# A change to a kernel

A Trainium2 kernel in Tile for eight cores. Each change is traced through the code before it is run; then its result is given, and at the end why.

## The inputs

From the reference program:

~~~python
kernel_name = 'mk_decoder_postln_d1_seqx_r4_8a495b'
~~~

The reference program's inputs, by name, type and shape, before any split over the cores:

~~~text
x: bfloat16 [4, 512, 256]
ctx_1024: bfloat16 [4, 1601, 256]
L0_attn_in_proj_w: bfloat16 [768, 256]
L0_attn_in_proj_b: bfloat16 [768]
L0_attn_out_proj_w: bfloat16 [256, 512]
L0_attn_out_proj_b: bfloat16 [256]
L0_attn_dyn_w: bfloat16 [240, 256]
L0_attn_dyn_b: bfloat16 [240]
L0_xattn_w_q: bfloat16 [256, 1024]
L0_xattn_w_kv: bfloat16 [256, 2048]
L0_xattn_w_out: bfloat16 [1024, 256]
L0_xattn_b_out: bfloat16 [256]
L0_ffn_Wg: bfloat16 [256, 8]
L0_ffn_W1: bfloat16 [8, 256, 512]
L0_ffn_b1: bfloat16 [8, 512]
L0_ffn_W2: bfloat16 [8, 512, 256]
L0_ffn_b2: bfloat16 [8, 256]
~~~

## The kernel

This version passes the check below.

~~~python
import concourse.bass as bass
import concourse.tile as tile
from concourse import mybir
from concourse.masks import make_identity
from concourse.kernels.custom_comms.mesh import tile_mesh_allgather_device
F32 = mybir.dt.float32
BF = mybir.dt.bfloat16
AF = mybir.ActivationFunctionType
ALU = mybir.AluOpType
AX = mybir.AxisListType
PSUM = bass.MemoryType.PSUM
EPS = 1e-5
L_MIN = 1e-15
L_MAX = 1e15
NK = 1601
NKT = 13
GROUPS = [[0, 1], [2, 3]]
UNITS = [(0, 0), (0, 1), (1, 1), (1, 0)]
ORDER = [(q, o, g) for q in range(2) for o, g in ((0, 0), (1, 0), (1, 1), (0, 1))]
ALL = [list(range(8))]
def input_shard_spec():
    return {
        "x": (None, "hbm", None),
        "ctx_1024": (("core_a", "core_b"), None, None),
    }
def kernel(tc, ins, outs):
    nc = tc.nc
    with (
        tc.tile_pool(name="const", bufs=1) as cp,
        tc.tile_pool(name="work", bufs=2) as wp,
        tc.tile_pool(name="pt", bufs=5) as pp,
        tc.tile_pool(name="ht", bufs=4) as hp_,
        tc.tile_pool(name="psS", bufs=2, space=PSUM) as psS,
        tc.tile_pool(name="psO", bufs=1, space=PSUM) as psO,
        tc.tile_pool(name="psM", bufs=2, space=PSUM) as psM,
    ):
        with tc.manual_schedule(engines={mybir.EngineType.PE, mybir.EngineType.SP, mybir.EngineType.Pool}):
            body(tc, nc, ins, outs, cp, wp, pp, hp_, psS, psO, psM)
def body(tc, nc, ins, outs, cp, wp, pp, hp_, psS, psO, psM):
    out = outs[0]
    x = ins["x"]
    ctx = ins["ctx_1024"]
    act = nc.scalar.copy
    dve = nc.vector.tensor_copy
    ident = cp.tile([128, 128], BF, name="ident")
    make_identity(nc, ident[:])
    ones0 = cp.tile([128, 128], BF, name="ones0")
    nc.vector.memset(ones0[:], 0.0)
    nc.vector.memset(ones0[0:1, :], 1.0)
    wsrc = cp.tile([128, 512], BF, name="wsrc")
    nc.vector.memset(wsrc[:], 0.0)
    brow = cp.tile([128, 1584], BF, name="brow")
    nc.vector.memset(brow[:], 0.0)
    epst = cp.tile([128, 1], F32, name="epst")
    nc.vector.memset(epst[:], EPS)
    p_pool = nc.gpsimd.partition_id()
    xT = cp.tile([128, 2, 1024], BF, name="xT")
    xTo = cp.tile([128, 2, 256], BF, name="xTo")
    xo = cp.tile([128, 2, 256], BF, name="xo")
    wiT = cp.tile([128, 2, 768], BF, name="wiT")
    dyT = cp.tile([128, 2, 304], BF, name="dyT")
    woT = cp.tile([128, 4, 256], BF, name="woT")
    cT = cp.tile([128, 2, 1616], BF, name="cT")
    dysel = cp.tile([64, 256], BF, name="dysel")
    clast = cp.tile([1, 256], BF, name="clast")
    wo = cp.tile([128, 2, 512], BF, name="wo")
    wop = cp.tile([128, 2, 512], BF, name="wop")
    bvp = cp.tile([128, 2], BF, name="bvp")
    wkv = cp.tile([128, 2, 1024], BF, name="wkv")
    wq = cp.tile([128, 2, 512], BF, name="wq")
    wout = cp.tile([128, 8, 256], BF, name="wout")
    wg = cp.tile([128, 2, 8], BF, name="wg")
    w1 = cp.tile([128, 2, 8, 512], BF, name="w1")
    w2 = cp.tile([128, 4, 8, 256], BF, name="w2")
    b1n = cp.tile([32, 128], BF, name="b1n")
    b2 = cp.tile([128, 256], BF, name="b2")
    dw = ins["L0_attn_dyn_w"]
    db = ins["L0_attn_dyn_b"]
    bi = ins["L0_attn_in_proj_b"]
    p_act = nc.scalar.partition_id()
    t_act = p_act // 2
    h_act = p_act % 2
    wkvv = ins["L0_xattn_w_kv"][:, :].rearrange("(k p) (a h c) -> p k a h c", p=128, a=2, h=2)
    for k in range(2):
        nc.scalar.dma_start(wkv[:, k, 0:512], wkvv[:, k, 0, bass.ds(h_act, 1), :])
    nc.scalar.dma_start(xo[:], x[bass.ds(t_act, 1), :, :].rearrange("o (q p) c -> p (o q) c", p=128))
    nc.sync.dma_start_transpose(cT[:, :, 0:1600], ctx[0, 0:1600, :])
    nc.sync.dma_start_transpose(wiT[:], ins["L0_attn_in_proj_w"][:, :])
    nc.sync.dma_start_transpose(xT[:], x[:, :, :].flatten_outer_dims())
    nc.scalar.dma_start(dysel[:], dw[:, :].rearrange("(h k) c -> h k c", k=15)[:, bass.ds(7 - t_act, 4), :])
    nc.scalar.dma_start(brow[0:1, 0:768], bi[:].unsqueeze(0))
    nc.scalar.dma_start(brow[0:1, 768:1008], db[:].unsqueeze(0))
    nc.scalar.dma_start(
        brow[0:1, 1008:1072].rearrange("p (h k) -> p h k", k=4),
        db[:].rearrange("(h k) -> h k", k=15)[:, bass.ds(7 - t_act, 4)].unsqueeze(0),
    )
    nc.sync.dma_start_transpose(dyT[:, :, 0:240], dw[:, :])
    nc.scalar.dma_start(bvp[:], bi[512:768].rearrange("(c p) -> p c", p=128))
    for k in range(2):
        nc.scalar.dma_start(wkv[:, k, 512:1024], wkvv[:, k, 1, bass.ds(h_act, 1), :])
    nc.scalar.dma_start(wo[:], ins["L0_attn_out_proj_w"][:, :].rearrange("(a p) c -> p a c", p=128))
    nc.scalar.preload_act_table_set("natural_log_exp_and_others")
    nc.sync.dma_start(clast[:], ctx[0, 1600:1601, :])
    nc.sync.dma_start(brow[0:1, 1072:1328], ins["L0_attn_out_proj_b"][:].unsqueeze(0))
    nc.sync.dma_start(brow[0:1, 1328:1584], ins["L0_xattn_b_out"][:].unsqueeze(0))
    h_sp = nc.sync.partition_id() % 2
    wqv = ins["L0_xattn_w_q"][:, :].rearrange("(k p) (h c) -> p k h c", p=128, h=2)
    for k in range(2):
        nc.sync.dma_start(wq[:, k, :], wqv[:, k, bass.ds(h_sp, 1), :])
    woutv = ins["L0_xattn_w_out"][:, :].rearrange("(g k p) c -> p g k c", p=128, g=2)
    nc.sync.dma_start(wout[:, 0:4, :], woutv[:, bass.ds(h_sp, 1), :, :].rearrange("p g k c -> p (g k) c"))
    nc.sync.dma_start(wout[:, 4:8, :], woutv[:, bass.ds(1 - h_sp, 1), :, :].rearrange("p g k c -> p (g k) c"))
    for a in range(2):
        for g in range(2):
            nc.gpsimd.tensor_copy(
                wop[:, a, g * 256 : (g + 1) * 256].rearrange("p (d h) -> p d h", h=16),
                wo[:, a, g * 256 : (g + 1) * 256].rearrange("p (h d) -> p d h", d=16),
            )
    iota8 = cp.tile([128, 8], F32, name="iota8")
    nc.gpsimd.iota(iota8[:], pattern=[[1, 8]], base=0, channel_multiplier=0, allow_small_or_imprecise_dtypes=True)
    vaug = cp.tile([128, NKT, 8, 65], BF, name="vaug")
    nc.gpsimd.memset(vaug[:, 12], 0.0)
    nc.gpsimd.memset(vaug[:, :, :, 64:65], 1.0)
    PR = []
    for i in range(2):
        t = cp.tile([128, 512], BF, name=f"PR{i}")
        nc.gpsimd.memset(t[:], 0.0)
        PR.append(t)
    nc.gpsimd.memset(b2[:], 0.0)
    def ffn_loads():
        nc.sync.dma_start(wg[:], ins["L0_ffn_Wg"][:, :].rearrange("(k p) c -> p k c", p=128))
        nc.sync.dma_start(b1n[:], ins["L0_ffn_b1"][:, :].rearrange("e (k p) -> (e k) p", p=128))
        nc.sync.dma_start(b2[0:8, :], ins["L0_ffn_b2"][:, :])
        for e in range(0, 8, 2):
            for i in range(2):
                nc.sync.dma_start(w1[:, :, e + i, :], ins["L0_ffn_W1"][e + i].rearrange("(k p) h -> p k h", p=128))
            for i in range(2):
                nc.sync.dma_start(w2[:, :, e + i, :], ins["L0_ffn_W2"][e + i].rearrange("(k p) d -> p k d", p=128))
    ffn_loads()
    def transpose(o, i):
        nc.tensor.transpose(o, i, ident[0 : i.shape[0], 0 : i.shape[0]])
    def mtile():
        return psM.tile([128, 512], F32, name="m")
    def mtileb():
        return psM.tile([128, 1024], BF, name="m")
    mm = nc.tensor.matmul
    def warm(n, w=512):
        ps = mtile()
        for i in range(n):
            mm(ps[:, 0:w], ones0[:], wsrc[:, 0:w], start=True, stop=True)
    vTo = cp.tile([128, 2, 256], BF, name="vTo")
    bvf = cp.tile([128, 2], F32, name="bvf")
    lg = [cp.tile([128, 19, 16], F32, name=f"lg{q}") for q in range(2)]
    qd = [cp.tile([128, 16, 16], BF, name=f"qd{q}") for q in range(2)]
    kvd = [cp.tile([128, 4, 2, 16, 16], BF, name=f"kvd{q}") for q in range(2)]
    W = [cp.tile([128, 2, 4, 16], BF, name=f"W{q}") for q in range(2)]
    prods = {}
    x1 = [cp.tile([128, 256], F32, name=f"x1_{q}") for q in range(2)]
    x1T = {(q, o): cp.tile([128, 256], BF, name=f"x1T{q}{o}") for q in range(2) for o in range(2)}
    QT = {u: cp.tile([128, 4, 128], BF, name=f"QT{u[0]}{u[1]}") for u in UNITS}
    KT = cp.tile([128, 4, NK], BF, name="KT")
    On = {u: cp.tile([128, 2, 260], BF, name=f"On{u[0]}{u[1]}") for u in UNITS}
    OT = [cp.tile([128, 8, 128], BF, name=f"OT{q}") for q in range(2)]
    rx = [cp.tile([128, 8, 256], BF, name=f"rx{q}") for q in range(2)]
    rO = [[cp.tile([128, 8, 260], BF, name=f"rO{q}{g}") for g in range(2)] for q in range(2)]
    rY = rx
    Op = [cp.tile([128, 2, 260], BF, name=f"Op{q}") for q in range(2)]
    def exchange(dst, src):
        tile_mesh_allgather_device(tc, dst[:], src, "R p f -> S p R f", replica_groups=ALL)
    def partner(r):
        return r[:].rearrange("p (a b) f -> p a b f", b=2)[:, bass.ds(p_pool // 2, 1), bass.ds(1 - p_pool % 2, 1), :]
    def x1_ex(q):
        exchange(rx[q], x1T[q, 0][:])
        nc.gpsimd.tensor_copy(x1T[q, 1][:].rearrange("p (a b f) -> p a b f", a=1, b=1), partner(rx[q]))
    def O_ex(q, g):
        exchange(rO[q][g], On[q, 1][:, g, :])
        nc.gpsimd.tensor_copy(Op[q][:, g, :].rearrange("p (a b f) -> p a b f", a=1, b=1), partner(rO[q][g]))
    def prep1():
        pst = mtileb()
        for k in range(2):
            for pt in range(2):
                transpose(pst[:, (k * 2 + pt) * 128 : (k * 2 + pt + 1) * 128], xo[:, pt, k * 128 : (k + 1) * 128])
        dve(xTo[:], pst[:, 0:512].rearrange("p (k c) -> p k c", k=2))
    def prep2():
        pst = mtileb()
        for k in range(2):
            transpose(pst[:, k * 64 : (k + 1) * 64], dysel[:, k * 128 : (k + 1) * 128])
        dve(dyT[:, :, 240:304], pst[:, 0:128].rearrange("p (k c) -> p k c", k=2))
        dve(bvf[:], bvp[:])
    def prep3():
        pst = mtileb()
        for c in range(4):
            for a in range(2):
                transpose(pst[:, c * 256 + a * 128 : c * 256 + (a + 1) * 128], wop[:, a, c * 128 : (c + 1) * 128])
        dve(woT[:], pst[:].rearrange("p (c e) -> p c e", c=4))
    def prep4():
        pst = mtileb()
        for k in range(2):
            transpose(pst[:, 2 * k : 2 * k + 1], clast[:, k * 128 : (k + 1) * 128])
        dve(cT[:, :, 1600:1601], pst[:, 0:4].rearrange("p (k c) -> p k c", k=2)[:, :, 0:1])
    def vproj_own():
        ps = mtile()
        for c in range(2):
            for k in range(2):
                mm(ps[:, c * 256 : (c + 1) * 256], wiT[:, k, 512 + c * 128 : 640 + c * 128], xTo[:, k, :], start=(c == 0 and k == 0), stop=(k == 1), skip_group_check=True)
        for c in range(2):
            nc.vector.tensor_scalar(vTo[:, c, :], ps[:, c * 256 : (c + 1) * 256], bvf[:, c : c + 1], None, op0=ALU.add)
    def a_q(q, eng):
        ps = mtile()
        for k in range(2):
            mm(ps[:, 0:256], xTo[:, k, q * 128 : (q + 1) * 128], wiT[:, k, 0:256], start=(k == 0), stop=False)
        mm(ps[:, 0:256], ones0[:], brow[:, 0:256], start=False, stop=True)
        eng(qd[q][:].rearrange("p d h -> p h d"), ps[:, 0:256].rearrange("p (h d) -> p h d", d=16))
    def a_kv(q, s, eng):
        ps = mtile()
        mm(ps[:, 256:512], ones0[:], brow[:, 512:768], start=True, stop=False, skip_group_check=True)
        for k in range(2):
            mm(ps[:], xT[:, k, s * 256 + q * 128 : s * 256 + (q + 1) * 128], wiT[:, k, 256:768], start=False, stop=(k == 1), skip_group_check=True)
        eng(kvd[q][:, s].rearrange("p a d h -> p a h d"), ps[:].rearrange("p (a h d) -> p a h d", a=2, d=16))
    def a_lg(q, eng):
        ps = mtile()
        for k in range(2):
            mm(ps[:, 0:304], vTo[:, k, q * 128 : (q + 1) * 128], dyT[:, k, :], start=(k == 0), stop=False)
        mm(ps[:, 0:304], ones0[:], brow[:, 768:1072], start=False, stop=True)
        eng(lg[q][:, 0:15, :].rearrange("p k h -> p h k"), ps[:, 0:240].rearrange("p (h k) -> p h k", k=15))
        eng(lg[q][:, 15:19, :].rearrange("p k h -> p h k"), ps[:, 240:304].rearrange("p (h k) -> p h k", k=4))
    def a_conv_softmax(q):
        l = lg[q]
        mx = wp.tile([128, 16], F32, name="mx")
        nc.vector.tensor_reduce(mx[:], l[:, 0:15, :].rearrange("p k h -> p h k"), axis=AX.X, op=ALU.max)
        nc.vector.tensor_sub(l[:], l[:], mx[:].unsqueeze(1).to_broadcast([128, 19, 16]))
        nc.scalar.activation(l[:], l[:], AF.Exp)
        zc = wp.tile([128, 16], F32, name="zc")
        nc.vector.tensor_reduce(zc[:], l[:, 0:15, :].rearrange("p k h -> p h k"), axis=AX.X, op=ALU.add)
        nc.vector.reciprocal(zc[:], zc[:])
        nc.vector.tensor_mul(W[q][:, 1], l[:, 15:19, :], zc[:].unsqueeze(1).to_broadcast([128, 4, 16]))
    def a_attn(q):
        prod = wp.tile([128, 4, 256], BF, name="prod")
        sc = wp.tile([128, 4, 16], F32, name="sc")
        nc.vector.tensor_mul(
            prod[:],
            kvd[q][:, :, 0].rearrange("p s d h -> p s (d h)"),
            qd[q][:].rearrange("p d h -> p (d h)").unsqueeze(1).to_broadcast([128, 4, 256]),
        )
        nc.vector.tensor_reduce(sc[:], prod[:].rearrange("p s (d h) -> p s h d", h=16), axis=AX.X, op=ALU.add)
        ma = wp.tile([128, 16], F32, name="ma")
        nc.vector.tensor_reduce(ma[:], sc[:].rearrange("p s h -> p h s"), axis=AX.X, op=ALU.max)
        nc.vector.tensor_sub(sc[:], sc[:], ma[:].unsqueeze(1).to_broadcast([128, 4, 16]))
        nc.scalar.activation(sc[:], sc[:], AF.Exp, scale=0.25)
        za = wp.tile([128, 16], F32, name="za")
        nc.vector.tensor_reduce(za[:], sc[:].rearrange("p s h -> p h s"), axis=AX.X, op=ALU.add)
        nc.vector.reciprocal(za[:], za[:])
        nc.vector.tensor_mul(W[q][:, 0], sc[:], za[:].unsqueeze(1).to_broadcast([128, 4, 16]))
    def a_prod(q, g):
        prod = wp.tile([128, 4, 16, 16], BF, name=f"prod2_{g}")
        nc.vector.tensor_mul(prod[:], kvd[q][:, :, 1], W[q][:, g].unsqueeze(2).to_broadcast([128, 4, 16, 16]))
        prods[q, g] = prod
    catT = [cp.tile([128, 4, 128], BF, name=f"catT{q}") for q in range(2)]
    def a_sum(q, g, eng):
        ps = mtile()
        prod = prods[q, g]
        for c in range(2):
            for s in range(4):
                mm(
                    ps[:, c * 128 : (c + 1) * 128],
                    prod[:, s, c * 8 : (c + 1) * 8, :].rearrange("p d h -> p (d h)"),
                    ident[:],
                    start=(c == 0 and s == 0), stop=(s == 3), skip_group_check=True,
                )
        eng(catT[q][:, g * 2 : g * 2 + 2, :], ps[:, 0:256].rearrange("p (c t) -> p c t", c=2))
    def layernorm(y, outs_):
        st = wp.tile([128, 6], F32, name="st")
        mv = wp.tile([128, 2], F32, name="mv")
        rs = wp.tile([128, 1], F32, name="rs")
        nc.vector.bn_stats(st[:], y)
        nc.vector.bn_aggr(mv[:], st[:])
        nc.scalar.activation(rs[:], mv[:, 1:2], AF.Ln, bias=epst[:])
        nc.scalar.activation(rs[:], rs[:], AF.Exp, scale=-0.5)
        for o in outs_:
            nc.vector.tensor_scalar(o, y, mv[:, 0:1], rs[:], op0=ALU.subtract, op1=ALU.mult)
    def a_out(q):
        ps = mtile()
        for c in range(4):
            mm(ps[:, 0:256], catT[q][:, c, :], woT[:, c, :], start=(c == 0), stop=False)
        mm(ps[:, 0:256], ones0[:], brow[:, 1072:1328], start=False, stop=True)
        y = wp.tile([128, 256], F32, name="y1")
        xb = wp.tile([128, 256], BF, name="x1b")
        nc.vector.tensor_add(y[:], ps[:, 0:256], xo[:, q])
        layernorm(y[:], [xb[:], x1[q][:]])
        return xb
    def to_T(dst, src):
        pst = mtileb()
        for k in range(2):
            transpose(pst[:, k * 128 : (k + 1) * 128], src[:, k * 128 : (k + 1) * 128])
        dve(dst, pst[:, 0:256])
    def qproj(u):
        ps = mtile()
        for i in range(4):
            for k in range(2):
                mm(ps[:, i * 128 : (i + 1) * 128], wq[:, k, i * 128 : (i + 1) * 128], x1T[u][:, k * 128 : (k + 1) * 128], start=(i == 0 and k == 0), stop=(k == 1), skip_group_check=True)
        dve(QT[u][:], ps[:].rearrange("p (h t) -> p h t", h=4))
    def kproj(hp, b, eng):
        ps = psS.tile([128, 2, 512], F32, name="s")
        n = 0
        for j in range(2):
            c0 = b * 1024 + j * 512
            m = min(512, NK - c0)
            n += m
            for k in range(2):
                mm(ps[:, j, 0:m], wkv[:, k, hp * 128 : (hp + 1) * 128], cT[:, k, c0 : c0 + m], start=(k == 0), stop=(k == 1))
        eng(KT[:, hp, b * 1024 : b * 1024 + n], ps[:].rearrange("p j c -> p (j c)")[:, 0:n])
    def kproj1(hp, c0):
        n = min(512, NK - c0)
        ps = mtile()
        for k in range(2):
            mm(ps[:, 0:n], wkv[:, k, hp * 128 : (hp + 1) * 128], cT[:, k, c0 : c0 + n], start=(k == 0), stop=(k == 1))
        dve(KT[:, hp, c0 : c0 + n], ps[:, 0:n])
    def vproj(b, eng):
        ps = psS.tile([128, 2, 512], F32, name="s")
        kts = [kt for kt in (2 * b, 2 * b + 1) if kt < NKT]
        n = min(128, NK - kts[0] * 128)
        for j, kt in enumerate(kts):
            for k in range(2):
                mm(ps[0:n, j, :], cT[:, k, kt * 128 : kt * 128 + n], wkv[:, k, 512:1024], start=(k == 0), stop=(k == 1))
        m = len(kts)
        eng(vaug[0:n, kts[0] : kts[0] + m, :, 0:64], ps[0:n, 0:m, :].rearrange("p j (h d) -> p j h d", d=64))
    chunks = []
    for q, o, gi in ORDER:
        u = (q, o)
        grp = GROUPS[gi]
        for hi, hp in enumerate(grp):
            for b in range(3):
                chunks.append((u, gi, [(hp, hi, kt) for kt in range(4 * b, 4 * b + 4)], hi == 0 and b == 0, False))
        chunks.append((u, gi, [(hp, hi, 12) for hi, hp in enumerate(grp)], False, True))
    ptile = {}
    oacc = {}
    def S(g):
        u, gi, items, first, rem = chunks[g]
        n = 65 if rem else 128
        ps = psS.tile([128, 2, 512], F32, name="s")
        for i, (hp, hi, kt) in enumerate(items):
            for j in range(2):
                mm(ps[0:n, j, i * 128 : (i + 1) * 128], KT[64 * j : 64 * j + 64, hp, kt * 128 : kt * 128 + n], QT[u][64 * j : 64 * j + 64, hp, :], start=True, stop=True)
        w = 128 * len(items)
        P = PR[len(oacc) % 2][:].rearrange("p (j w) -> p j w", j=2) if rem else pp.tile([128, 2, 512], BF, name="P")
        nc.scalar.activation(P[0:n, :, 0:w], ps[0:n, :, 0:w], AF.Exp, scale=0.125)
        ptile[g] = P
    def AV(g):
        u, gi, items, first, rem = chunks[g]
        if first:
            oacc[u, gi] = [psO.tile([128, 4, 65], F32, name=f"o{r}") for r in range(2)]
        ot = oacc[u, gi]
        P = ptile[g]
        for i, (hp, hi, kt) in enumerate(items):
            for j in range(2):
                for r in range(2):
                    mm(
                        ot[r][:, hi * 2 + j, :],
                        P[64 * r : 64 * r + 64, j, i * 128 : (i + 1) * 128],
                        vaug[64 * r : 64 * r + 64, kt, hp * 2 + j, :],
                        start=(first and i == 0 and j == 0), stop=rem, skip_group_check=True,
                    )
        if rem:
            osb = wp.tile([128, 4, 65], F32, name="osb")
            rl = wp.tile([128, 4, 1], F32, name="rl")
            dve(osb[:], ot[0][:])
            nc.vector.tensor_add(osb[:], ot[1][:], osb[:])
            nc.vector.reciprocal(rl[:], osb[:, :, 64:65])
            nc.vector.tensor_mul(
                On[u][:, gi, 0:256].rearrange("p (h d) -> p h d", d=64),
                osb[:, :, 0:64],
                rl[:].to_broadcast([128, 4, 64]),
            )
            dve(On[u][:, gi, 256:260], osb[:, :, 64])
    def oT(q, own, g):
        src = On[q, 0] if own else Op[q]
        pst = mtileb()
        for i in range(2):
            transpose(pst[:, i * 128 : (i + 1) * 128], src[:, g, i * 128 : (i + 1) * 128])
        o = (0 if own else 4) + 2 * g
        dve(OT[q][:, o : o + 2, :], pst[:, 0:256].rearrange("p (h t) -> p h t", t=128))
    b1T = cp.tile([128, 32], F32, name="b1T")
    x2T = [cp.tile([128, 256], BF, name=f"x2T{q}") for q in range(2)]
    x2 = [cp.tile([128, 256], F32, name=f"x2_{q}") for q in range(2)]
    score = [cp.tile([128, 8], F32, name=f"score{q}") for q in range(2)]
    scb = [cp.tile([128, 128], BF, name=f"scb{q}") for q in range(2)]
    acc = [cp.tile([128, 256], F32, name=f"acc{q}") for q in range(2)]
    yo = [cp.tile([128, 256], BF, name=f"yo{q}") for q in range(2)]
    for q in range(2):
        nc.gpsimd.memset(scb[q][:], 0.0)
    hTs = {}
    x2bs = {}
    def f_b1():
        pst = mtileb()
        transpose(pst[:, 0:32], b1n[:])
        dve(b1T[:], pst[:, 0:32])
    y2p = [cp.tile([128, 256], F32, name=f"y2p{q}") for q in range(2)]
    def f_out_a(q, slots):
        ps = mtile()
        for i, hp in enumerate(slots):
            mm(ps[:, 0:256], OT[q][:, hp, :], wout[:, hp, :], start=(i == 0), stop=False)
        mm(ps[:, 0:256], ones0[:], brow[:, 1328:1584], start=False, stop=True)
        nc.vector.tensor_add(y2p[q][:], ps[:, 0:256], x1[q][:])
    def f_out_b(q, slots):
        ps = mtile()
        for i, hp in enumerate(slots):
            mm(ps[:, 0:256], OT[q][:, hp, :], wout[:, hp, :], start=(i == 0), stop=(i == len(slots) - 1))
        y = wp.tile([128, 256], F32, name="y2")
        xb = wp.tile([128, 256], BF, name="x2b")
        nc.vector.tensor_add(y[:], ps[:, 0:256], y2p[q][:])
        layernorm(y[:], [xb[:], x2[q][:]])
        x2bs[q] = xb
    def f_gate(q):
        ps = mtile()
        for k in range(2):
            mm(ps[:, 0:8], x2T[q][:, k * 128 : (k + 1) * 128], wg[:, k, :], start=(k == 0), stop=(k == 1))
        gl = wp.tile([128, 8], F32, name="gl")
        dve(gl[:], ps[:, 0:8])
        m8 = wp.tile([128, 8], F32, name="m8")
        ix = wp.tile([128, 8], mybir.dt.uint32, name="ix")
        nc.vector.max(m8[:], gl[:])
        nc.vector.max_index(ix[:], m8[:], gl[:])
        ixf = wp.tile([128, 2], F32, name="ixf")
        dve(ixf[:], ix[:, 0:2])
        dd = wp.tile([128, 2], F32, name="dd")
        nc.vector.tensor_sub(dd[:, 1:2], m8[:, 1:2], m8[:, 0:1])
        nc.scalar.activation(dd[:, 1:2], dd[:, 1:2], AF.Exp)
        nc.vector.tensor_scalar(dd[:, 0:1], dd[:, 1:2], 1.0, None, op0=ALU.add)
        nc.vector.reciprocal(dd[:, 0:1], dd[:, 0:1])
        nc.vector.tensor_mul(dd[:, 1:2], dd[:, 1:2], dd[:, 0:1])
        s1 = wp.tile([128, 2, 8], F32, name="s1")
        for i in range(2):
            nc.vector.tensor_scalar(s1[:, i], iota8[:], ixf[:, i : i + 1], dd[:, i : i + 1], op0=ALU.is_equal, op1=ALU.mult)
        nc.vector.tensor_add(score[q][:], s1[:, 0], s1[:, 1])
        dve(scb[q][:, 0:8], score[q][:])
    def f_b2(q):
        pst = mtileb()
        transpose(pst[:, 0:128], scb[q][:])
        scT = wp.tile([128, 128], BF, name="scT")
        dve(scT[:], pst[:, 0:128])
        ps = mtile()
        mm(ps[:, 0:256], scT[:], b2[:], start=True, stop=True)
        nc.vector.tensor_add(acc[q][:], ps[:, 0:256], acc[q][:])
    def f_h(q, e, alloc, eng):
        ps = alloc()
        for m in range(4):
            for k in range(2):
                mm(ps[:, m * 128 : (m + 1) * 128], w1[:, k, e, m * 128 : (m + 1) * 128], x2T[q][:, k * 128 : (k + 1) * 128], start=(m == 0 and k == 0), stop=(k == 1), skip_group_check=True)
        hT = hp_.tile([128, 4, 128], BF, name="hT")
        for m in range(4):
            b = b1T[:, e * 4 + m : e * 4 + m + 1]
            if eng == "act":
                nc.scalar.activation(hT[:, m, :], ps[:, m * 128 : (m + 1) * 128], AF.Relu, bias=b)
            else:
                nc.vector.tensor_scalar(hT[:, m, :], ps[:, m * 128 : (m + 1) * 128], b, 0.0, op0=ALU.add, op1=ALU.max)
        hTs[q, e] = hT
    def f_y(q, e, alloc):
        ps = alloc()
        hT = hTs[q, e]
        for m in range(4):
            mm(ps[:, 0:256], hT[:, m, :], w2[:, m, e, :], start=(m == 0), stop=(m == 3))
        nc.vector.scalar_tensor_tensor(acc[q][:], ps[:, 0:256], score[q][:, e : e + 1], (x2 if e == 0 else acc)[q][:], op0=ALU.mult, op1=ALU.add)
    def f_fin(q):
        layernorm(acc[q][:], [yo[q][:]])
    ov = out[:, :, :].rearrange("t (h q p) c -> p (t h) q c", h=2, p=128)
    def finish(q):
        f_fin(q)
        exchange(rY[q], yo[q][:])
        nc.sync.dma_start(ov[:, 0:4, q, :], rY[q][:, 0:4, :])
        nc.sync.dma_start(ov[:, 4:8, q, :], rY[q][:, 4:8, :])
    okt = cp.tile([128, 2, 2, 8], BF, name="okt")
    rF = cp.tile([128, 8, 32], BF, name="rF")
    ones = cp.tile([128, 1], BF, name="ones")
    nc.gpsimd.memset(ones[:], 1.0)
    flag = cp.tile([1, 1], mybir.dt.int32, name="flag")
    def g_check(q):
        for o, t in ((0, On[q, 0]), (1, Op[q])):
            lo = wp.tile([128, 2, 4], BF, name="lo")
            hi = wp.tile([128, 2, 4], BF, name="hi")
            nc.gpsimd.tensor_scalar(lo[:], t[:, :, 256:260], L_MIN, None, op0=ALU.is_gt)
            nc.gpsimd.tensor_scalar(hi[:], t[:, :, 256:260], L_MAX, None, op0=ALU.is_lt)
            nc.gpsimd.tensor_mul(okt[:, q, o, :].rearrange("p (g h) -> p g h", g=2), lo[:], hi[:])
    def g_exchange():
        exchange(rF, okt[:].rearrange("p q o h -> p (q o h)"))
    def g_flag():
        ps = mtile()
        mm(ps[0:1, 0:256], ones[:], rF[:].rearrange("p r f -> p (r f)"), start=True, stop=True)
        tot = wp.tile([1, 1], F32, name="tot")
        nc.vector.tensor_reduce(tot[:], ps[0:1, 0:256], axis=AX.X, op=ALU.add)
        nc.vector.tensor_scalar(flag[:], tot[:], 128.0 * 256.0, None, op0=ALU.is_lt)
    def redo():
        Pf = kvd[0][:].rearrange("p s a d h -> p (s a d h)")
        PT = kvd[1][:].rearrange("p s a d h -> p (s a d h)")
        h = nc.sync.partition_id() % 2
        for s in range(2):
            if s == 1:
                for k in range(2):
                    nc.sync.dma_start(wq[:, k, :], wqv[:, k, bass.ds(1 - h, 1), :])
                    for a in range(2):
                        nc.sync.dma_start(wkv[:, k, a * 512 : (a + 1) * 512], wkvv[:, k, a, bass.ds(1 - h, 1), :])
                for hp in range(4):
                    for b in range(2):
                        kproj(hp, b, act)
                for b in range(7):
                    vproj(b, act)
                for q in range(2):
                    qproj((q, 0))
            for q in range(2):
                for hp in range(4):
                    for j in range(2):
                        pss = []
                        mx = wp.tile([128, 2], F32, name="rmx")
                        for b in range(2):
                            ps = psS.tile([128, 2, 512], F32, name="s")
                            n = 0
                            for i in range(2):
                                c0 = b * 1024 + i * 512
                                m = min(512, NK - c0)
                                n += m
                                mm(ps[:, i, 0:m], QT[q, 0][64 * j : 64 * j + 64, hp, :], KT[64 * j : 64 * j + 64, hp, c0 : c0 + m], start=True, stop=True)
                            f = ps[:].rearrange("p i c -> p (i c)")[:, 0:n]
                            nc.vector.tensor_reduce(mx[:, b : b + 1], f, axis=AX.X, op=ALU.max)
                            pss.append((f, n))
                        nm = wp.tile([128, 1], F32, name="rnm")
                        nc.vector.tensor_reduce(nm[:], mx[:], axis=AX.X, op=ALU.max)
                        nc.vector.tensor_scalar(nm[:], nm[:], -0.125, None, op0=ALU.mult)
                        for b, (f, n) in enumerate(pss):
                            nc.scalar.activation(Pf[:, b * 1024 : b * 1024 + n], f, AF.Exp, bias=nm[:], scale=0.125)
                        for b in range(0, NKT, 4):
                            pst = mtileb()
                            nb = min(4, NKT - b)
                            for i in range(nb):
                                n = min(128, NK - (b + i) * 128)
                                nc.tensor.transpose(pst[0:n, i * 128 : (i + 1) * 128], Pf[:, (b + i) * 128 : (b + i) * 128 + n], ident[:])
                            n = min(128, NK - b * 128)
                            dve(PT[0:n, b * 128 : (b + nb) * 128], pst[0:n, 0 : nb * 128])
                        po = psO.tile([128, 65], F32, name="o0")
                        for kt in range(NKT):
                            n = min(128, NK - kt * 128)
                            mm(po[:], PT[0:n, kt * 128 : (kt + 1) * 128], vaug[0:n, kt, hp * 2 + j, :], start=(kt == 0), stop=(kt == NKT - 1))
                        rl = wp.tile([128, 1], F32, name="rrl")
                        nc.vector.reciprocal(rl[:], po[:, 64:65])
                        g, c = divmod(hp * 128 + j * 64, 256)
                        nc.vector.tensor_scalar(On[q, 0][:, g, c : c + 64], po[:, 0:64], rl[:], None, op0=ALU.mult)
                for g in range(2):
                    pst = mtileb()
                    for i in range(2):
                        transpose(pst[:, i * 128 : (i + 1) * 128], On[q, 0][:, g, i * 128 : (i + 1) * 128])
                    o = s * 4 + g * 2
                    dve(OT[q][:, o : o + 2, :], pst[:, 0:256].rearrange("p (h t) -> p h t", t=128))
        for q in range(2):
            f_out_a(q, (0, 1, 2, 3))
            f_out_b(q, (4, 5, 6, 7))
            to_T(x2T[q][:], x2bs[q])
            f_gate(q)
            for e in range(8):
                f_h(q, e, mtile, "act")
                f_y(q, e, mtile)
            f_b2(q)
            finish(q)
    warm(14)
    kproj(0, 0, act)
    prep1()
    prep2()
    kproj(1, 0, act)
    vproj_own()
    kproj(2, 0, act)
    a_lg(0, act)
    a_q(0, act)
    for s in range(4):
        a_kv(0, s, act)
    a_conv_softmax(0)
    a_attn(0)
    a_prod(0, 0)
    a_prod(0, 1)
    prep4()
    kproj(0, 1, act)
    vproj(0, act)
    kproj(1, 1, act)
    vproj(1, act)
    prep3()
    vproj(2, act)
    vproj(3, act)
    a_sum(0, 0, act)
    a_sum(0, 1, act)
    vproj(4, act)
    a_out_xb = a_out(0)
    vproj(5, act)
    kproj(2, 1, act)
    vproj(6, act)
    to_T(x1T[0, 0][:], a_out_xb)
    x1_ex(0)
    kproj(3, 0, act)
    qproj((0, 0))
    fill = {}
    def at(g, fn, *a):
        fill.setdefault(g, []).append((fn, a))
    state = {}
    cs = list(range(0, NK, 512))
    at(0, a_lg, 1, dve)
    at(0, a_q, 1, dve)
    at(1, a_conv_softmax, 1)
    at(2, a_kv, 1, 0, dve)
    at(4, qproj, (0, 1))
    at(6, a_kv, 1, 1, dve)
    at(6, a_kv, 1, 2, dve)
    at(8, a_kv, 1, 3, dve)
    at(8, kproj1, 3, cs[2])
    at(9, a_attn, 1)
    at(9, a_prod, 1, 1)
    at(9, a_prod, 1, 0)
    at(10, kproj1, 3, cs[3])
    at(10, oT, 0, True, 0)
    at(14, a_sum, 1, 1, dve)
    at(14, a_sum, 1, 0, dve)
    at(18, lambda: state.__setitem__("xb", a_out(1)))
    at(18, f_b1)
    at(19, O_ex, 0, 0)
    at(22, lambda: to_T(x1T[1, 0][:], state["xb"]))
    at(22, O_ex, 0, 1)
    at(22, x1_ex, 1)
    at(24, qproj, (1, 0))
    at(26, oT, 0, False, 0)
    at(30, qproj, (1, 1))
    at(30, oT, 0, False, 1)
    at(32, oT, 0, True, 1)
    at(34, f_out_a, 0, (0, 1, 4, 5, 6, 7))
    at(34, f_out_b, 0, (2, 3))
    at(38, lambda: to_T(x2T[0][:], x2bs[0]))
    at(40, f_gate, 0)
    for e in range(8):
        at(40 + 2 * e, f_h, 0, e, mtile, "dve")
        if e < 6:
            at(44 + 2 * e, f_y, 0, e, mtile)
    at(42, oT, 1, True, 0)
    at(44, O_ex, 1, 0)
    at(49, oT, 1, False, 0)
    at(50, O_ex, 1, 1)
    at(50, g_check, 0)
    NCH = len(chunks)
    S(0)
    S(1)
    for g in range(NCH):
        if g + 2 < NCH:
            S(g + 2)
        for fn, a in fill.pop(g, []):
            fn(*a)
        if g >= 1:
            AV(g - 1)
    AV(NCH - 1)
    assert not fill
    f_y(0, 6, mtile)
    f_y(0, 7, mtile)
    oT(1, False, 1)
    f_out_a(1, (4, 5, 6, 7, 0, 1))
    oT(1, True, 1)
    f_out_b(1, (2, 3))
    f_b2(0)
    g_check(1)
    g_exchange()
    warm(8)
    to_T(x2T[1][:], x2bs[1])
    def halloc(e):
        if e % 2 == 0:
            return lambda: psS.tile([128, 512], F32, name="s")
        return mtile
    def yalloc(e):
        return lambda: psO.tile([128, 256], F32, name=f"o{e % 2}")
    AHEAD = 4
    engs = ["act", "act", "dve", "act", "act", "dve", "act", "act"]
    f_h(1, 0, halloc(0), engs[0])
    f_gate(1)
    for e in range(1, AHEAD):
        f_h(1, e, halloc(e), engs[e])
    finish(0)
    for e in range(8):
        f_y(1, e, yalloc(e))
        if e + AHEAD < 8:
            f_h(1, e + AHEAD, halloc(e + AHEAD), engs[e + AHEAD])
        if e == 2:
            f_b2(1)
        if e == 6:
            g_flag()
    finish(1)
    fl = nc.values_load(flag[:], min_val=0, max_val=1)
    with tc.If(fl != 0, preferred_fallthrough_block=False):
        redo()
~~~

## The check

Each version is built for the chip and then run in the instruction-level simulator with its race detector on. The run must end, and the outputs must be finite and agree with the reference within bounds. A version can fail by a data race, a semaphore race, a deadlock, NaN or inf, wrong values, a read of memory that it has not written, or a refusal by the build. The simulator fills memory that was never written with NaN and refuses most reads of bytes that still belong to an earlier tile. Tile gives a tile its slot at its first write; tiles of one tag take their slots in the order in which the code first writes them, while other ready work may be reordered; a deadlock over slots is found when the kernel is built.

## Change 1, to the kernel above

~~~diff
--- before.py
+++ after.py
@@ -80,26 +80,27 @@
     p_act = nc.scalar.partition_id()
     t_act = p_act // 2
     h_act = p_act % 2
+    t_pool = p_pool // 2
     wkvv = ins["L0_xattn_w_kv"][:, :].rearrange("(k p) (a h c) -> p k a h c", p=128, a=2, h=2)
+    nc.sync.dma_start_transpose(cT[:, :, 0:1600], ctx[0, 0:1600, :])
+    nc.sync.dma_start_transpose(wiT[:], ins["L0_attn_in_proj_w"][:, :])
+    nc.sync.dma_start_transpose(xT[:], x[:, :, :].flatten_outer_dims())
+    nc.sync.dma_start_transpose(dyT[:, :, 0:240], dw[:, :])
     for k in range(2):
         nc.scalar.dma_start(wkv[:, k, 0:512], wkvv[:, k, 0, bass.ds(h_act, 1), :])
     nc.scalar.dma_start(xo[:], x[bass.ds(t_act, 1), :, :].rearrange("o (q p) c -> p (o q) c", p=128))
-    nc.sync.dma_start_transpose(cT[:, :, 0:1600], ctx[0, 0:1600, :])
-    nc.sync.dma_start_transpose(wiT[:], ins["L0_attn_in_proj_w"][:, :])
-    nc.sync.dma_start_transpose(xT[:], x[:, :, :].flatten_outer_dims())
     nc.scalar.dma_start(dysel[:], dw[:, :].rearrange("(h k) c -> h k c", k=15)[:, bass.ds(7 - t_act, 4), :])
-    nc.scalar.dma_start(brow[0:1, 0:768], bi[:].unsqueeze(0))
-    nc.scalar.dma_start(brow[0:1, 768:1008], db[:].unsqueeze(0))
-    nc.scalar.dma_start(
+    nc.scalar.preload_act_table_set("natural_log_exp_and_others")
+    nc.gpsimd.dma_start(bvp[:], bi[512:768].rearrange("(c p) -> p c", p=128))
+    nc.gpsimd.dma_start(brow[0:1, 0:768], bi[:].unsqueeze(0))
+    nc.gpsimd.dma_start(brow[0:1, 768:1008], db[:].unsqueeze(0))
+    nc.gpsimd.dma_start(
         brow[0:1, 1008:1072].rearrange("p (h k) -> p h k", k=4),
-        db[:].rearrange("(h k) -> h k", k=15)[:, bass.ds(7 - t_act, 4)].unsqueeze(0),
+        db[:].rearrange("(h k) -> h k", k=15)[:, bass.ds(7 - t_pool, 4)].unsqueeze(0),
     )
-    nc.sync.dma_start_transpose(dyT[:, :, 0:240], dw[:, :])
-    nc.scalar.dma_start(bvp[:], bi[512:768].rearrange("(c p) -> p c", p=128))
     for k in range(2):
-        nc.scalar.dma_start(wkv[:, k, 512:1024], wkvv[:, k, 1, bass.ds(h_act, 1), :])
-    nc.scalar.dma_start(wo[:], ins["L0_attn_out_proj_w"][:, :].rearrange("(a p) c -> p a c", p=128))
-    nc.scalar.preload_act_table_set("natural_log_exp_and_others")
+        nc.gpsimd.dma_start(wkv[:, k, 512:1024], wkvv[:, k, 1, bass.ds(p_pool % 2, 1), :])
+    nc.gpsimd.dma_start(wo[:], ins["L0_attn_out_proj_w"][:, :].rearrange("(a p) c -> p a c", p=128))
     nc.sync.dma_start(clast[:], ctx[0, 1600:1601, :])
     nc.sync.dma_start(brow[0:1, 1072:1328], ins["L0_attn_out_proj_b"][:].unsqueeze(0))
     nc.sync.dma_start(brow[0:1, 1328:1584], ins["L0_xattn_b_out"][:].unsqueeze(0))
@@ -234,15 +235,13 @@
         nc.vector.tensor_reduce(zc[:], l[:, 0:15, :].rearrange("p k h -> p h k"), axis=AX.X, op=ALU.add)
         nc.vector.reciprocal(zc[:], zc[:])
         nc.vector.tensor_mul(W[q][:, 1], l[:, 15:19, :], zc[:].unsqueeze(1).to_broadcast([128, 4, 16]))
+    sct = [cp.tile([128, 4, 16], F32, name=f"sct{q}") for q in range(2)]
+    def a_score(q, s):
+        prod = wp.tile([128, 256], BF, name="prod")
+        nc.vector.tensor_mul(prod[:], kvd[q][:, s, 0].rearrange("p d h -> p (d h)"), qd[q][:].rearrange("p d h -> p (d h)"))
+        nc.vector.tensor_reduce(sct[q][:, s], prod[:].rearrange("p (d h) -> p h d", h=16), axis=AX.X, op=ALU.add)
     def a_attn(q):
-        prod = wp.tile([128, 4, 256], BF, name="prod")
-        sc = wp.tile([128, 4, 16], F32, name="sc")
-        nc.vector.tensor_mul(
-            prod[:],
-            kvd[q][:, :, 0].rearrange("p s d h -> p s (d h)"),
-            qd[q][:].rearrange("p d h -> p (d h)").unsqueeze(1).to_broadcast([128, 4, 256]),
-        )
-        nc.vector.tensor_reduce(sc[:], prod[:].rearrange("p s (d h) -> p s h d", h=16), axis=AX.X, op=ALU.add)
+        sc = sct[q]
         ma = wp.tile([128, 16], F32, name="ma")
         nc.vector.tensor_reduce(ma[:], sc[:].rearrange("p s h -> p h s"), axis=AX.X, op=ALU.max)
         nc.vector.tensor_sub(sc[:], sc[:], ma[:].unsqueeze(1).to_broadcast([128, 4, 16]))
@@ -561,29 +560,30 @@
     warm(14)
     kproj(0, 0, act)
     prep1()
+    kproj(1, 0, act)
+    a_q(0, act)
+    vproj_own()
+    kproj(2, 0, dve)
     prep2()
-    kproj(1, 0, act)
-    vproj_own()
-    kproj(2, 0, act)
-    a_lg(0, act)
-    a_q(0, act)
     for s in range(4):
         a_kv(0, s, act)
-    a_conv_softmax(0)
+        a_score(0, s)
+    a_lg(0, act)
     a_attn(0)
     a_prod(0, 0)
+    a_conv_softmax(0)
     a_prod(0, 1)
     prep4()
     kproj(0, 1, act)
     vproj(0, act)
     kproj(1, 1, act)
     vproj(1, act)
+    vproj(2, act)
     prep3()
-    vproj(2, act)
     vproj(3, act)
     a_sum(0, 0, act)
     a_sum(0, 1, act)
-    vproj(4, act)
+    vproj(4, dve)
     a_out_xb = a_out(0)
     vproj(5, act)
     kproj(2, 1, act)
@@ -606,6 +606,8 @@
     at(6, a_kv, 1, 2, dve)
     at(8, a_kv, 1, 3, dve)
     at(8, kproj1, 3, cs[2])
+    for s in range(4):
+        at((2, 6, 6, 8)[s], a_score, 1, s)
     at(9, a_attn, 1)
     at(9, a_prod, 1, 1)
     at(9, a_prod, 1, 0)
~~~

### Trace

Step 1. The hunks in order.
- Loads: the four transposing loads (`cT`, `wiT`, `xT`, `dyT`), all on the SP queue, now come first in the code, ahead of the Activation loads. `bvp`, three `brow` pieces, the value half of `wkv` and `wo` move from the Activation queue to the Pool queue. `t_pool = p_pool // 2` is new, and the table preload comes earlier on Activation.
- `a_attn`: the product over four `s` is split into `a_score(q, s)`. It uses `prod` with shape [128, 256] BF (pool `work`, bufs 2) and a constant tile `sct{q}` [128, 4, 16] F32. The `sc` tag disappears.
- Prologue: `a_q(0)` precedes `vproj_own`, `prep2` follows `kproj(2, 0, dve)`, `a_lg(0)` follows the `a_kv`/`a_score` loop, `a_attn` precedes `a_conv_softmax`, `vproj(2)` precedes `prep3`, and `vproj(4)` evacuates with `dve`.
- Fill: `a_score(1, s)` is appended at 2, 6, 6, 8.

Step 2. Are the Pool loads legal? None transposes. `bi`, `db`, `wkvv` and `wo` are loaded into BF tiles, and the same sources went through the Activation queue before. The Trainium skill's DMA page ties casts to GpSimd and transposes to SP/ACT, so a plain copy issued from Pool fits even if a dtype differed. All four transposes remain on `nc.sync`, one stream, so its warning about two transposing streams is not met.

Step 3. Are the runtime offsets on the right engine? `p_pool = nc.gpsimd.partition_id()` is defined above the loads. `t_pool` is used only in a `nc.gpsimd.dma_start`, and `bass.ds(p_pool % 2, 1)` likewise. The existing `partner` also uses `p_pool // 2` on Pool. For core 7, `t_pool` = 3 and 7 - 3 = 4, so rows 4..7 of 15; for core 0, rows 7..10. These match `7 - t_act`. `wkvv[:, k, 1, ds, :]` yields [128, 1, 512] against a [128, 512] destination, the form that was printed before on Activation.

Step 4. Manual schedule on PE, SP and Pool: Pool now executes its list as written. Can a Pool instruction wait for something issued later on Pool? The order is `make_identity`, `partition_id`, `bvp`, three `brow`, two `wkv`, `wo`, then the `wop` copies. The `brow` pieces wait for `nc.vector.memset(brow[:], 0.0)`, which depends on nothing. The `wop` copies wait for `wo`, issued before them. No cycle arises.

Is the order of the zero memset and the row loads kept? The memset is written earlier in the code and Tile tracks the write-after-write, so row 0 receives its bias last. The remaining rows stay zero, and `ones0` has only row 0 set. The SP loads write columns 1072:1584, disjoint from Pool's 0:1072.

Step 5. SP order: the four transposes wait on nothing written in this kernel. `dyT[:, :, 0:240]` is disjoint from `prep2`'s 240:304, and `cT` 0:1600 from `prep4`'s 1600. `dyT` has rows of 304 BF, so k = 1 starts at 608 bytes, a multiple of 32; `cT` rows are 3232 bytes, 101 × 32. These destinations are unchanged.

Step 6. `a_score` shapes. `kvd[q]` is [128, 4, 2, 16, 16]; `kvd[q][:, s, 0]` is [128, 16, 16] and `p d h -> p (d h)` gives [128, 256]. `qd` gives [128, 256]. The product lands in `prod[:]`. The reduction input `p (d h) -> p h d` with h=16 is [128, 16, 16], reduced on X to [128, 16]; `sct[q][:, s]` is [128, 16]. The output is F32, as before, so low-precision accumulation does not come up. The sum runs over d for each h, the same terms as the old `p s h d`.

Is the name `prod` shared with `a_prod`? There the tag is `prod2_{g}`, explicitly named, so no sharing occurs. The `prod` tag is now 512 bytes per slot instead of 2048. `sct` adds 2 × 256 bytes while `sc` releases 2 × 256, so SBUF shrinks.

Step 7. Are all `sct` parts written before `a_attn`? For q = 0, s = 0..3 each follows its `a_kv(0, s, act)`. `a_q(0)` precedes, so `qd[0]` is written. For q = 1, the lists are appended in code order: at 2, `a_kv(1,0)` then `a_score(1,0)`; at 6, `a_kv` 1 and 2, then scores 1 and 2; at 8, `a_kv(1,3)`, `kproj1`, `a_score(1,3)`; at 9, `a_attn(1)`. `qd[1]` comes from `a_q` at 0. The index `(2, 6, 6, 8)[s]` is evaluated at registration. `fill.pop(g)` empties each key, so `assert not fill` still holds.

`a_attn` then changes `sc` in place (subtract, Exp), with no later reader of the raw scores. `redo` does not call it. `sct` is defined in `body` before any call to either function.

Step 8. Prologue dependencies. `a_q(0)` reads `xTo` (from `prep1`), `wiT` and `brow`; all are satisfied. `vproj_own` reads `bvf[:, c:c+1]`. Who writes `bvf`? `prep2` has `dve(bvf[:], bvp[:])`, and `prep2` is now called after `vproj_own`:

`a_q(0, act)` / `vproj_own()` / `kproj(2, 0, dve)` / `prep2()`.

In the old order `prep2()` stood before `kproj(1, 0, act)` and so before `vproj_own()`. Is there another writer? `bvf = cp.tile([128, 2], F32, name="bvf")` is only an allocation; no memset or other copy names it. The DMA writes `bvp`, not `bvf`. Thus `nc.vector.tensor_scalar(vTo[:, c, :], ..., bvf[:, c : c + 1], ...)` is traced as a read of a tile with no earlier write.

Step 9. Could the scheduler repair this by moving the copy forward? Vector is outside the manual set and may be reordered, but Tile records dependencies in trace order: the later copy to `bvf` becomes a write after the read and must wait for it. Nothing makes the read wait for the write. Moreover a tile gets its slot at its first write, so at the read `bvf` has no slot, and either the builder refuses it or the simulator meets NaN bytes. The printed lines do not show how the build treats a read before any write; both outcomes name memory that was never written. If the bytes were read, NaN would enter `vTo` and then `lg[0]`.

Step 10. The remaining places. `a_lg(0)` reads `dyT` 240:304 after `prep2`, in order. `a_prod(0, 0)` needs `W[0][:, 0]` from `a_attn`; `a_prod(0, 1)` needs `W[0][:, 1]` from `a_conv_softmax`; both come first. `prep3` still precedes `a_out(0)`, which reads `woT`. PSUM tags `m` and `s` rotate with each user evacuated right after its matmuls, so `kproj(2, 0, dve)` and `vproj(4, dve)` only change the evacuating engine.

Step 11. Weighing: the loads, split scores and queue moves hold. The certain fault is `vproj_own` reading `bvf` ahead of its sole writer in `prep2`, on every schedule. The forecast is a read of never-written memory, found at the build or at that first read; NaN downstream would be its later sign.

Verdict before the run: it reads memory that it has not written, or goes out of bounds (chance of passing: 3 in 100).

### Result

The version read memory that it had not written, or went out of bounds.

~~~text
concourse.bass_interp.WorkerFailure: Worker process crashed during simulation: 1 (exit code 1), 2 (exit code 1), 3 (exit code 1), 4 (exit code 1), 5 (exit code 1), 6 (exit code 1), 7 (exit code 1), 8 (exit code 1)
Worker 1 raised RuntimeError: Attempt to read data for sbuf tensor bvf_214 (id: 36) accessed memory that's uninitialized
(The other workers' errors are in this exception's `raised`, and on stderr.)
~~~

## Trying a fix

Step 8 already found this: the message names `bvf_214`, uninitialized, and `vproj_own` reads `bvf` before `prep2` makes its only write. The copy from `bvp` must come first. Placing it at the head of `vproj_own` keeps the late `prep2`. No other printed read has this slip.

~~~diff
--- before.py
+++ after.py
@@ -188,5 +188,4 @@
             transpose(pst[:, k * 64 : (k + 1) * 64], dysel[:, k * 128 : (k + 1) * 128])
         dve(dyT[:, :, 240:304], pst[:, 0:128].rearrange("p (k c) -> p k c", k=2))
-        dve(bvf[:], bvp[:])
     def prep3():
         pst = mtileb()
@@ -201,4 +200,5 @@
         dve(cT[:, :, 1600:1601], pst[:, 0:4].rearrange("p (k c) -> p k c", k=2)[:, :, 0:1])
     def vproj_own():
+        dve(bvf[:], bvp[:])
         ps = mtile()
         for c in range(2):
~~~

The copy now precedes both `tensor_scalar` reads in trace order, so they wait for it, and it waits for the Pool load of `bvp`. `vproj_own` is called once, so `bvf` keeps a single write. No tile, space or PE instruction is added. The remaining risk is a second fault among the moved loads or the split scores, hidden because the run stopped early; their orders and shapes recount cleanly. Chance of passing: 93 in 100.

The patched version passed the check.

The run confirms that `bvf` was the only fault the check could see; the patched version was not run on a chip. The patch cures the fault: the copy is traced before both reads. `prep2` stays late, and nothing of the change is given up. The end of `prep1` would also serve, since it runs before `vproj_own` and after the load of `bvp`.

## Why change 1 failed

Tile takes dependencies from the order in which the code is traced: a read waits only for writes traced before it, and a write traced later waits for the read. Before the change, the call `prep2()` stood ahead of `vproj_own()`, so `dve(bvf[:], bvp[:])` was traced before the two `tensor_scalar` reads of `bvf`.

A chip would be harmed too (not run): the bias operand would be whatever those bytes held, so `vTo` and the logits would be wrong.

The trace in hindsight. Step 8 decided it, and step 9's ordering argument holds. The first result settles the doubt that step 9 left open: the build went through and the simulator refused the read, before any NaN could travel.

Step 10 is false where it says of the PSUM tags "each user evacuated right after its matmuls". The first user of tag `m` in the prologue, `warm(14)`, is never evacuated: `warm` only runs `mm(ps[:, 0:w], ones0[:], wsrc[:, 0:w], start=True, stop=True)`. No fault follows, and that function is unchanged.

Step 10's conclusion on `kproj(2, 0, dve)` and `vproj(4, dve)` is borne out by the patched version, which keeps both and passed.

To carry over. When a change moves calls to helper functions, list every tile each helper writes as a side effect, small bias copies included, and check that every write that a reader needs is still traced before that reader.
